# Layer-1 row staging ring `HP` widened from four to eight slots, with new slot numbering and store semaphores

A Trainium2 kernel in raw Bass, reviewed for correctness before it was run.

## The reference

~~~python
import numpy as np
import jax
import jax.numpy as jnp
def _softmax(x, axis=-1):
    return jax.nn.softmax(x, axis=axis)
def _gelu(x):
    return jax.nn.gelu(x, approximate=True)
def _silu(x):
    return jax.nn.silu(x)
def _sigmoid(x):
    return jax.nn.sigmoid(x)
def _layernorm(x, axis=-1, eps=1e-05):
    m = jnp.mean(x, axis=axis, keepdims=True)
    v = jnp.var(x, axis=axis, keepdims=True)
    return (x - m) / jnp.sqrt(v + eps)
def _scatter_add(tgt, idx, src, axis=0):
    return tgt.at[idx].add(src)
def _segment_sum(src, seg, n):
    return jax.ops.segment_sum(src, seg, n)
kernel_name = 'mk_adaln_d2_jaxref_r4_3f2461'
def setup_inputs(seed: int=0):
    np.random.seed(seed)
    _w = jnp.asarray
    def _L0_attn_setup():
        import jax, jax.numpy as jnp
        import numpy as np
        PI = float(np.pi)
        EPS = 1e-06
        key = jax.random.key(seed)
        k1, k2, k3, k4, k5 = jax.random.split(key, 5)
        B, T, D, H, Dh = (4, 1024, 256, 16, 64)
        def xavier(k, shape):
            fan_in, fan_out = (shape[-2], shape[-1])
            lim = float(np.sqrt(6.0 / (fan_in + fan_out)))
            return jax.random.uniform(k, shape, jnp.float32, -lim, lim)
        return {'query': jax.random.normal(k1, (B, T, D), jnp.float32), 'W_Q': xavier(k2, (H, D, 1)), 'W_K': xavier(k3, (H, D, 1)), 'W_V': xavier(k4, (H, D, Dh)), 'W_O': xavier(k5, (D, Dh, H))}
    _L0_attn_in = _L0_attn_setup()
    def _L0_ffn_setup():
        import jax, jax.numpy as jnp
        import numpy as np
        B, S, D, F, E, K = (4, 512, 256, 1024, 4, 2)
        key = jax.random.key(seed)
        k = jax.random.split(key, 6)
        x = jax.random.normal(k[0], (B, S, D), jnp.float32)
        router_w = jax.random.normal(k[1], (D, E), jnp.float32) * D ** (-0.5)
        router_b = jnp.zeros((E,), jnp.float32)
        w1 = jax.random.normal(k[2], (E, D, F), jnp.float32) * 0.02
        w3 = jax.random.normal(k[3], (E, D, F), jnp.float32) * 0.02
        w2 = jax.random.normal(k[4], (E, F, D), jnp.float32) * 0.02
        return {'x': x, 'router_w': router_w, 'router_b': router_b, 'w1': w1, 'w3': w3, 'w2': w2}
    _L0_ffn_in = _L0_ffn_setup()
    _L0_c = _w((lambda *s: np.random.randn(*s).astype(np.float32) * 0.05)(8, 256))
    _L0_wmod = _w((lambda *s: np.random.randn(*s).astype(np.float32) * 0.05)(256, 6 * 256) * 256 ** (-0.5))
    def _L1_attn_setup():
        import jax, jax.numpy as jnp
        import numpy as np
        H = 16
        G = 4
        DIM = 256
        HD = DIM // H // G
        key = jax.random.key(seed)
        k1, k2, k3 = jax.random.split(key, 3)
        x = jax.random.normal(k1, (8, 1024, DIM), dtype=jnp.float32)
        w_qkvw = jax.random.normal(k2, (DIM, 4 * DIM), dtype=jnp.float32) * 0.02
        w_out = jax.random.normal(k3, (DIM, DIM), dtype=jnp.float32) * 0.02
        return {'x': x, 'w_qkvw': w_qkvw, 'w_out': w_out}
    _L1_attn_in = _L1_attn_setup()
    def _L1_ffn_setup():
        import jax, jax.numpy as jnp
        import numpy as np
        B, S, H, FFN, E = (2, 512, 256, 1024, 8)
        key = jax.random.key(seed)
        k0, k1, k2, k3 = jax.random.split(key, 4)
        return {'hidden_states': jax.random.normal(k0, (B, S, H), dtype=jnp.float32), 'Wr': jax.random.normal(k1, (H, E), dtype=jnp.float32) * 0.02, 'br': jnp.zeros((E,), dtype=jnp.float32), 'W1': jax.random.normal(k2, (E, H, FFN), dtype=jnp.float32) * 0.02, 'W2': jax.random.normal(k3, (E, FFN, H), dtype=jnp.float32) * 0.02}
    _L1_ffn_in = _L1_ffn_setup()
    _L1_c = _w((lambda *s: np.random.randn(*s).astype(np.float32) * 0.05)(8, 256))
    _L1_wmod = _w((lambda *s: np.random.randn(*s).astype(np.float32) * 0.05)(256, 6 * 256) * 256 ** (-0.5))
    _d = {'L0_attn_query': _L0_attn_in['query'], 'L0_attn_W_Q': _L0_attn_in['W_Q'], 'L0_attn_W_K': _L0_attn_in['W_K'], 'L0_attn_W_V': _L0_attn_in['W_V'], 'L0_attn_W_O': _L0_attn_in['W_O'], 'L0_ffn_router_w': _L0_ffn_in['router_w'], 'L0_ffn_router_b': _L0_ffn_in['router_b'], 'L0_ffn_w1': _L0_ffn_in['w1'], 'L0_ffn_w3': _L0_ffn_in['w3'], 'L0_ffn_w2': _L0_ffn_in['w2'], 'L0_c': _L0_c, 'L0_wmod': _L0_wmod, 'L1_attn_w_qkvw': _L1_attn_in['w_qkvw'], 'L1_attn_w_out': _L1_attn_in['w_out'], 'L1_ffn_Wr': _L1_ffn_in['Wr'], 'L1_ffn_br': _L1_ffn_in['br'], 'L1_ffn_W1': _L1_ffn_in['W1'], 'L1_ffn_W2': _L1_ffn_in['W2'], 'L1_c': _L1_c, 'L1_wmod': _L1_wmod}
    _x0 = _d['L0_attn_query']
    _d['L0_attn_query'] = jax.random.normal(jax.random.fold_in(jax.random.key(seed), 1), (8, 512, 256), dtype=_x0.dtype)
    del _x0
    return _d
def reference(L0_attn_query, L0_attn_W_Q, L0_attn_W_K, L0_attn_W_V, L0_attn_W_O, L0_ffn_router_w, L0_ffn_router_b, L0_ffn_w1, L0_ffn_w3, L0_ffn_w2, L0_c, L0_wmod, L1_attn_w_qkvw, L1_attn_w_out, L1_ffn_Wr, L1_ffn_br, L1_ffn_W1, L1_ffn_W2, L1_c, L1_wmod):
    def _L0_attn_ref(query, W_Q, W_K, W_V, W_O):
        import jax, jax.numpy as jnp
        import numpy as np
        PI = float(np.pi)
        EPS = 1e-06
        q = jnp.einsum('btd,hdo->btho', query, W_Q)
        k = jnp.einsum('btd,hdo->btho', query, W_K)
        V = jnp.einsum('btd,hde->bthe', query, W_V)
        q = jnp.tanh(q) * (PI / 4)
        k = jnp.tanh(k) * (PI / 4)
        cos_k, sin_k = (jnp.cos(k), jnp.sin(k))
        cos_q, sin_q = (jnp.cos(q), jnp.sin(q))
        cos_KV = jnp.cumsum(cos_k * V, axis=1)
        sin_KV = jnp.cumsum(sin_k * V, axis=1)
        heads = cos_q * cos_KV + sin_q * sin_KV
        cos_K = jnp.cumsum(cos_k, axis=1)
        sin_K = jnp.cumsum(sin_k, axis=1)
        denom = cos_q * cos_K + sin_q * sin_K + EPS
        heads = heads / denom
        return jnp.einsum('deh,bthe->btd', W_O, heads)
    def _L0_ffn_ref(x, router_w, router_b, w1, w3, w2):
        import jax, jax.numpy as jnp
        import numpy as np
        B, S, D, F, E, K = (4, 512, 256, 1024, 4, 2)
        b, s, d = x.shape
        T = b * s
        e = router_w.shape[1]
        xf = x.reshape(T, d)
        logits = xf @ router_w + router_b
        probs = jax.nn.softmax(logits, axis=-1)
        top_p, top_i = jax.lax.top_k(probs, K)
        top_p = top_p / jnp.sum(top_p, axis=-1, keepdims=True)
        gates = jnp.zeros((T, e), xf.dtype).at[jnp.arange(T)[:, None], top_i].add(top_p)
        h = jax.nn.silu(jnp.einsum('td,edf->etf', xf, w1)) * jnp.einsum('td,edf->etf', xf, w3)
        expert_out = jnp.einsum('etf,efd->etd', h, w2)
        out = jnp.einsum('te,etd->td', gates, expert_out)
        return out.reshape(b, s, d)
    def _L1_attn_ref(x, w_qkvw, w_out):
        import jax, jax.numpy as jnp
        import numpy as np
        H = 16
        G = 4
        DIM = 256
        HD = DIM // H // G
        B, S, dim = x.shape
        qkvw = x @ w_qkvw
        chunks = jnp.split(qkvw, G, axis=-1)
        subs = [jnp.split(t, G, axis=-1) for t in chunks]
        q = jnp.concatenate([subs[i][0] for i in range(4)], axis=0)
        k = jnp.concatenate([subs[i][1] for i in range(4)], axis=0)
        v = jnp.concatenate([subs[i][2] for i in range(4)], axis=0)
        w = jnp.concatenate([subs[i][3] for i in range(4)], axis=0)
        def shp(t):
            return t.reshape(B * G, H, -1, HD).swapaxes(1, 2)
        q, k, v = (shp(q), shp(k), shp(v))
        w = w.reshape(B * G, H, -1, HD)
        scale = HD ** (-0.5)
        scores = q @ k.swapaxes(-2, -1) * scale
        attn = jax.nn.softmax(scores, axis=-1)
        o = (attn @ v).swapaxes(1, 2).reshape(B, S, dim)
        return o * w.reshape(B, S, dim) @ w_out
    def _L1_ffn_ref(hidden_states, Wr, br, W1, W2):
        import jax, jax.numpy as jnp
        import numpy as np
        B, S, H, FFN, E = (2, 512, 256, 1024, 8)
        b, s, h = hidden_states.shape
        x = hidden_states.reshape(-1, h)
        route = jax.nn.sigmoid(x @ Wr + br)
        max_prob = jnp.max(route, axis=1, keepdims=True)
        max_ind = jnp.argmax(route, axis=1)
        out = jnp.zeros_like(x)
        n_experts = Wr.shape[1]
        for e in range(n_experts):
            mask = (max_ind == e)[:, None].astype(x.dtype)
            y = jax.nn.gelu(x @ W1[e], approximate=False) @ W2[e]
            out = out + mask * y
        out = out * max_prob
        return out.reshape(b, s, h)
    x = L0_attn_query
    mod = (_silu(L0_c) @ L0_wmod).reshape(L0_c.shape[0], 6, 1, -1)
    sa, ca, ga, sb, cb, gb = (mod[:, 0], mod[:, 1], mod[:, 2], mod[:, 3], mod[:, 4], mod[:, 5])
    ga = (2 * (ga >= 0) - 1) * jnp.maximum(jnp.abs(ga), 0.25)
    gb = (2 * (gb >= 0) - 1) * jnp.maximum(jnp.abs(gb), 0.25)
    h = _layernorm(x, axis=-1) * (1 + ca) + sa
    x = x + ga * _L0_attn_ref(h, L0_attn_W_Q, L0_attn_W_K, L0_attn_W_V, L0_attn_W_O)
    h = _layernorm(x, axis=-1) * (1 + cb) + sb
    x = x + gb * _L0_ffn_ref(h, L0_ffn_router_w, L0_ffn_router_b, L0_ffn_w1, L0_ffn_w3, L0_ffn_w2)
    mod = (_silu(L1_c) @ L1_wmod).reshape(L1_c.shape[0], 6, 1, -1)
    sa, ca, ga, sb, cb, gb = (mod[:, 0], mod[:, 1], mod[:, 2], mod[:, 3], mod[:, 4], mod[:, 5])
    ga = (2 * (ga >= 0) - 1) * jnp.maximum(jnp.abs(ga), 0.25)
    gb = (2 * (gb >= 0) - 1) * jnp.maximum(jnp.abs(gb), 0.25)
    h = _layernorm(x, axis=-1) * (1 + ca) + sa
    x = x + ga * _L1_attn_ref(h, L1_attn_w_qkvw, L1_attn_w_out)
    h = _layernorm(x, axis=-1) * (1 + cb) + sb
    x = x + gb * _L1_ffn_ref(h, L1_ffn_Wr, L1_ffn_br, L1_ffn_W1, L1_ffn_W2)
    return x
_drawn_inputs = setup_inputs
def setup_inputs(seed=0):
    import zlib
    import numpy as np
    out = dict(_drawn_inputs(seed))
    spreads = {'L0_ffn_router_b': (0.0, 0.8), 'L1_ffn_br': (0.0, 0.8)}
    factors = {'L0_ffn_router_w': 8.0,
     'L0_ffn_w1': 8.0,
     'L0_ffn_w3': 8.0,
     'L0_ffn_w2': 8.0,
     'L1_attn_w_qkvw': 8.0,
     'L1_attn_w_out': 8.0,
     'L1_ffn_Wr': 3.664,
     'L1_ffn_W1': 3.486,
     'L1_ffn_W2': 3.4,
     'L1_c': 3.372,
     'L1_wmod': 3.383}
    for name, (base, spread) in spreads.items():
        noise = np.random.default_rng([zlib.crc32(name.encode()), seed]).standard_normal(out[name].shape)
        drawn = base * np.exp(spread * noise) if base else spread * noise
        out[name] = jnp.asarray(drawn.astype(out[name].dtype))
    for name, factor in factors.items():
        out[name] = (out[name] * factor).astype(out[name].dtype)
    return out
~~~

## The kernel before

This version passed the check below.

Parts that the change does not touch are left out, as marked.

~~~python
import math
import concourse.bass as bass
from concourse import mybir
fp32 = mybir.dt.float32
i32 = mybir.dt.int32
f16 = mybir.dt.float16
ALU = mybir.AluOpType
ACT = mybir.ActivationFunctionType
AX = mybir.AxisListType
B, S, D = 8, 512, 256
T = B * S
NT = T // 128
PI = math.pi
BIGW = 39680
HALVES = ((0, 0), (0, 1), (1, 0))
FLAT = "p a b -> p (a b)"
KONST = 14
SIGNALS = """konst silu cT_ps cT modc_ps modc modg gr_ps gr bn rs_v rs_a nmr xn xT_ps v_d hi lo qk_ps
w_hi w_lo th ck_hi ck_lo kc_ps dn V_ps kvf kva kv_hi kv_lo cum cum_b rd hd hdT_ps ht_hi ht_lo pr_ps yg cv_hi cv_lo
sc_ps sc hr hs_hi hs_hp hs_lo hT_ps hT hT_d lg_ps rw_hi rw_lo rt rt_a rt_p rt_ps it a1_a mp_ps
tn_ps hTc up_ps su um ut_hi ut_lo dn_ps y gt_ps gt
pp_ps gw_ps gw
# ... lines 23 to 49 left out
def program(nc, x_in, wqk_in, wv_in, wo_in, rw_in, rb_in, w1_in, w3_in, w2_in, c0_in, m0_in,
# ... lines 51 to 53 left out
    with ctx:
        def sb(name, shape, dt=fp32):
            return ctx.enter_context(nc.sbuf_tensor(name, shape, dt))
        def dram(name, shape, dt=fp32):
            return nc.dram_tensor(name, shape, dt, kind="Internal").ap()
        s = {n: ctx.enter_context(nc.semaphore(n)) for n in SIGNALS}
        def slots(name, n):
            return [ctx.enter_context(nc.semaphore(f"{name}{i}")) for i in range(n)]
# ... lines 62 to 68 left out
        X = sb("X", [128, NT, D])
        BIG = sb("BIG", [128, BIGW])
# ... lines 71 to 79 left out
        MC = sb("MC", [128, 2, 2, 8, 8], f16)
# ... lines 81 to 89 left out
        ps = [ctx.enter_context(nc.psum_tensor(f"ps{i}", [128, 512], fp32)) for i in range(8)]
# ... lines 91 to 120 left out
        CS = area(2, D, parts=8)
# ... lines 122 to 125 left out
        QC, QS, TH = area(NT, 32), area(NT, 32), area(NT, 32)
# ... lines 127 to 130 left out
        GB = area(8, D)
# ... lines 132 to 134 left out
        KVF = area.ring(2, 2, 1024)
        KVP = area.pairs(3, 2, 1024)
        TM = area.ring(2, 2, 1024)
        HT = area.pairs(2, 8, 128)
        SC = area.ring(2, 2 * D)
# ... lines 140 to 149 left out
        R_AFTER, R_SPLIT = 5, 6
# ... lines 151 to 156 left out
        PARTS = ((0, 0, 4), (0, 4, 12), (1, 0, 6), (1, 6, 12))
        A_TICKS = NT + 8
        T_PART, T_GATES, T_GB = 12, 15, (22, 23, 24, 25)
        T_ROUND, T_PIECES = (4, 14, 15, 18, 19), (5, 16, 24)
        T_TANH, T_KEYS, T_SUMS, T_VALUES = 25, 30, 31, (33, 35)
        AHEAD, C_FIRST = 8, 3
# ... lines 163 to 166 left out
        VR = [("v", 0, 0), ("v", 0, 1), ("v", 1, 0), ("v", 1, 1)]
# ... lines 168 to 173 left out
        WD, WG = [dram("WD0", [128, 4 * 3 * 4096], f16), dram("WD1", [128, 8 * 4096], f16)], dram("WG", [8 * 128, 4096], f16)
        class Moe:
            def __init__(self, l, E, CH, w_rt, b_rt, gated):
# ... lines 177 to 185 left out
                NS = self.NS
# ... lines 187 to 193 left out
                base = area.at
                self.RWf, self.RW, self.RB = area(2, E), area.pair(2, E), area(E)
                self.LG = area(NT, E)
                if l:
                    self.HR = area.ring(4, D)
                    self.HP = area.ring(4, 2, D, dt=f16)
                self.HTR = area.ring(2 if l else 3, 4, 128, dt=f16)
                assert not l or area.at <= 35968
                late_words = area.at
                self.MX, self.W3, self.PR = area(NT), area(NT, E), area(NT, E)
                self.AL = area(NT, E, dt=f16)
                self.OHs, self.WS = area(CH, NT, E), area(CH, NT, E)
                self.OH = [self.OHs[:, c] for c in range(CH)]
                self.SLs = area(CH, NT)
                self.dec, self.first = area(E), area(E, NT)
                self.CI, self.zz = area(E, NT), area(E)
                self.n_i = area(E).bitcast(i32)
                self.n_p, self.ends, self.bases = area(E), area(E), area(E)
                self.PS = area(NT, E)
# ... lines 213 to 253 left out
        PT, GT = dram("PT", [2 * T, 1]), dram("GT", [8, D])
        M = [Moe(0, 4, 2, rw_in, rb_in, True), Moe(1, 8, 1, wr_in, br_in, False)]
        WA, WB = dram("WA", [128, 4096], f16), dram("WB", [8, 128, 1024], f16)
        CV = [len(m.slabs) for m in M]
        C_HEADS, C_OUT = CV[1], CV[1] + 2
        N_CV = [CV[0], CV[1] + 10]
# ... lines 260 to 267 left out
        per_layer = {n: 0 for n in SIGNALS}
        for n, total in dict(sc_ps=8, hr=2 * NT, hs_hi=NT, hs_lo=NT, hT_ps=NT, hT=NT // 2, lg_ps=NT, rw_hi=1, rw_lo=1,
                             rt_a=1, rt_p=1, rt_ps=2, it=8, a1_a=4 * M[0].CH, mp_ps=4 * M[0].CH,
                             tn_ps=M[0].NG, hTc=M[0].NG, up_ps=8 * M[0].NG, su=4 * M[0].NG,
                             ut_hi=4 * M[0].NG, ut_lo=4 * M[0].NG, dn_ps=M[0].NS, y=M[0].NS,
                             cv_hi=CV[0], cv_lo=CV[0]).items():
            per_layer[n] = total
        rt_at = {}
        def at(l, n):
            return per_layer[n] if l else 0
        slot_base = {}
        for l in range(2):
            NS = M[l].NS
            slot_base[l] = dict(
                hi=[0] * 6 if l == 0 else [16 * len(range(k, M[0].NS, 4)) if k < 4 else 0 for k in range(6)],
                y=[0, 0] if l == 0 else [16 * len(range(k, M[0].NS, 2)) for k in range(2)],
                hb=0 if l == 0 else 128, r=0 if l == 0 else 32, ew=0 if l == 0 else 512,
                cv=0 if l == 0 else 16 * (CV[0] // 2), sv=0 if l == 0 else 32 * (CV[0] // 2))
        GB1 = Area(BIGW - 2048)(8, D)
        area = Area(0)
        HF = [area.pair(2, 2048)]
        KQ = area(16, 128)
        VT, WT = area.ring(3, 64, 16), area.ring(3, 16, 64)
        PB = area.ring(2, 4, 2, 256)
        aw_at = 2 * area.at
        Wq = area.pair(2, 1024)
        GW = Area(area.at).ring(2, 2, D)
        WUG = area.ring(2, 2, 2, D, dt=f16)
        assert area.at == 19 * 1024
        QT = [None, Area(area.at)(4, 2, 16, 16)]
        xnr, vr1 = area.ring(4, D), area.ring(4, 2, 128)
        SM = area.ring(4, 2, 16)
        negid, seld = area(128), area(32)
        assert area.at <= 4 * 3 * 2048
        PV = area.ring(2, 2, 16, 5, 16)
        OB = area.ring(2, 16, 16, 5)
        QT[0] = area(4, 2, 16, 16)
        OF = area(16, 64)
        assert area.at <= 32768
        area = Area(33792)
        OI, OIT = area.ring(2, D), area.ring(2, 2, 2, 128, dt=f16)
# ... lines 309 to 315 left out
        EB = (5, 7)
        OW = dram("OW", [T * 4, 64])
        OWv = OW.rearrange("(t p r) f -> t p (r f)", p=128, r=4)
        N_FIRST, N_SECOND, N_THIRD, N_FOURTH, N_FIFTH, N_PROJECT = 5, 6, 7, 8, 9, 14
        N_TICKS = NT + N_FIFTH + 1
        T_TURN, T_START = range(N_PROJECT + 16, N_PROJECT + 20), NT + 6
# ... lines 322 to 342 left out
        NQ = 64
        N_IN, N_LATE = 24, 28
# ... lines 345 to 358 left out
        O_TURN, O_OUT, O_MEASURE = range(3)
        def out_at(q, stage):
            return [n for n in range(N_LATE) if (13 + 2 * n if n < N_IN else 36 + n) + stage == q]
        L_TURN, L_LESS, L_OUT, L_MEASURE = 10, 11, 12, 16
        def late_at(t, stage):
            return [n for n in range(N_LATE, NT) if n - N_LATE + stage == t]
        LATE_RS = ((slice(0, 20), 24), (slice(24, 28), 24), (slice(20, 24), 28), (slice(28, 32), 32))
# ... lines 366 to 368 left out
        row_no_pool = [[sum(row_by_pool(l, r) for r in range(i + 1)) for i in range(NT)] for l in range(2)]
        def row_tile(l, n):
            return out_tile(n) if l else n
        def pm_by(q):
# ... lines 373 to 379 left out
        T_GW = (1, 2, 6, 10)
        def sync(e):
            sp = Lane(e)
            xv = x_in.rearrange("(t p) d -> p t d", p=128)
            def load_x(k, a, b):
                e.dma_start(X[:, a:b, :], xv[:, a:b, :]).then_inc(ld_x[k], 16)
            m0, m1 = (m.rearrange("(k p) n -> p k n", p=128) for m in (m0_in, m1_in))
            e.dma_start(CS[:, 0, :], c0_in).then_inc(ld_c, 16)
# ... lines 388 to 442 left out
            def weights_in(l, i):
                n = M[l].E * M[l].span // M[l].pieces
                for k in range(2):
                    sp.wait_ge(st_cv[k], slot_base[l]["sv"] + 32 * (CV[l] // 2))
                e.dma_start(BIG16[:, i * n:(i + 1) * n], WD[l][:, i * n:(i + 1) * n]).then_inc(ld_ew, 16)
            def router_in(l):
                m = M[l]
                e.dma_start(m.RWf, m.w_rt.rearrange("(k p) n -> p k n", p=128)).then_inc(ld_r, 16)
                e.dma_start(m.RB, m.b_rt.unsqueeze(0).broadcast_to([128, m.E])).then_inc(ld_r, 16)
            def rows_out(l, i):
                sp.wait_ge(s["hs_lo"], at(l, "hs_lo") + i + 1)
                if l == 0:
                    e.dma_start(M[0].HBv[:, i, :].rearrange("p (a t) -> p a t", a=4), turned[:, :, 128 * i:128 * i + 128]).then_inc(st_hb[i % 4], 16)
                else:
                    e.dma_start(M[1].HBv[:, row_tile(1, i), 0:2 * D], M[1].HP[i % 4].rearrange(FLAT)).then_inc(st_hb[i % 4], 16)
            def x_back(g):
                if g == 0:
                    sp.wait_ge(st_x, 16 * NT)
                    for k in range(2):
                        sp.wait_ge(st_y[k], 16 * len(range(k, M[0].NS, 2)))
                at4 = [v.rearrange("p (h b t) d -> p h b t d", h=2, b=4)[:, g // 4, :, g % 4, :] for v in (X, M[0].XDv)]
                e.dma_start(at4[0], at4[1]).then_inc(ld_m[g][0], 16)
            def x0_out(n):
                sp.wait_ge(s["yg"], 2 * n + 2)
                e.dma_start(M[0].XDv[:, n, :], X[:, n, :]).then_inc(st_x, 16)
            def gates_out(p):
                sp.wait_ge(s["gw"], p + 1)
                for b in (2 * p, 2 * p + 1):
                    e.dma_start(M[1].HBv[:, 4 * b:4 * b + 4, 2 * D:], bc(GW[p % 2].bitcast(f16)[:, b % 2, :], 1, 4)).then_inc(ld_w[p % 2], 16)
            def x_out(n):
                sp.wait_ge(s["wx"], n + 1)
# ... lines 474 to 491 left out
            for i in (13, 14):
                weights_in(0, i)
            sp.wait_ge(s["hT_ps"], NT)
            for k in range(4):
                sp.wait_ge(st_hb[k], 128)
            for i in range(11):
                weights_in(0, i)
            sp.wait_ge(s["gt"], 1)
            e.dma_start(GT, GB1[0:8, 0, :]).then_inc(ld_c, 16)
            sp.wait_ge(s["rt"], rt_at[0, "GV"])
            e.dma_start(PT.rearrange("(p n) o -> p (n o)", p=128), M[0].GVs.rearrange(FLAT)).then_inc(ld_c, 16)
            sp.wait_ge(s["rt"], rt_at[0, "yi"])
            for k in range(4):
                sp.wait_ge(st_hb[k], 128)
            for j in range(M[0].NS):
                if convert_at(j) is not None:
# ... lines 508 to 512 left out
            for k in range(2):
                sp.wait_ge(st_cv[k], slot_base[1]["sv"] + 32 * len(range(k, N_CV[1], 2)))
            e.dma_start(BIG16[:, aw_at:aw_at + 4096], WA).then_inc(ld_aw, 16)
            for g in range(3, NT // 4):
# ... lines 517 to 592 left out
            for k in range(2):
                sp.wait_ge(st_y[k], slot_base[1]["y"][k] + 16 * len(range(k, M[1].NS, 2)))
        def tensor(e):
            pe = Lane(e)
# ... lines 597 to 748 left out
            def rows_turn(n):
# ... lines 750 to 755 left out
                for kk in range(4):
                    m = e.transpose(bank16(1 + n % 3)[:, kk, :], turned[:, kk, 128 * n:128 * n + 128], ident16[:, :])
                m.then_inc(s["hT_ps"], 1)
            def logits(n):
                m_ = M[0]
# ... lines 761 to 776 left out
            def pre_tick(l, t):
                m_ = M[l]
                for k, i in steps(NT, 7, t):
                    if k == 6:
                        pe.wait_ge(s["rw_lo"], at(l, "rw_lo") + 1)
                        pe.wait_ge(s["hT"], at(l, "hT") + i + 1)
                        for kk in range(2):
                            for p, (a, w) in enumerate(HALVES):
                                m = mm(m_.lgp[:, row_tile(l, i), :], m_.HTR[i % 2][:, 2 * a + kk, :], m_.RW[w][:, kk, :],
                                       kk == 0 and p == 0, kk == 1 and p == 2)
                        m.then_inc(s["lg_ps"], 1)
                    if k == 4:
                        pe.wait_ge(s["hs_lo"], at(l, "hs_lo") + i + 1)
                        if i >= 2:
                            pe.wait_ge(s["hT"], at(l, "hT") + i - 1)
                        flat = m_.HP[i % 4].rearrange(FLAT)
                        for kk in range(4):
                            m = e.transpose(bank16(6 + i % 2)[:, kk, :], flat[:, kk * 128:(kk + 1) * 128], ident16[:, :])
                        m.then_inc(s["hT_ps"], 1)
                    if k == 0 and i % 4 == 2 and i // 4 < 7:
                        scale_rows(l, i // 4 + 1)
            def scale_rows(l, g):
                b = row_tile(l, 4 * g) // 4
                if g >= 2:
                    pe.wait_ge(s["hr"], at(l, "hr") + 8 * (g - 2) + 8)
# ... lines 802 to 842 left out
            def reg(l, j):
                regs.pop(j - 3, None)
                pe.wait_ge(s["rt"], rt_at[l, "ei"])
                pe.wait_ge(ld_ew, slot_base[l]["ew"] + 16 * M[l].pieces)
                regs[j] = e.value_load(M[l].ei[0:1, j:j + 1], min_val=0, max_val=(M[l].E - 1) * M[l].span)
            def weight(l, j, w, to, n):
# ... lines 849 to 910 left out
            def second_experts():
                l, m_ = 1, M[1]
                NS = m_.NS
                def turn(j):
                    if j >= 2:
                        pe.wait_ge(s["hTc"], at(l, "hTc") + j - 1)
                    pe.wait_ge(ld_hi[j % 6], slot_base[l]["hi"][j % 6] + 16 * (j // 6 + 1))
                    for k in range(4):
                        m = e.transpose(bank16(6 + j % 2)[:, k, :], m_.HIN[j % 6][:, k * 128:(k + 1) * 128], ident16[:, :])
# ... lines 920 to 1057 left out
            def out_less(n):
                pe.wait_ge(s["o_hi"], n + 1)
                mm(out_banks(n)[0], neg16[:, :], OIT[out_slot(n)[1]][:, 0].rearrange(FLAT), False, True).then_inc(s["o_ng"], 1)
            def out_project(n):
                o, ot, w = out_banks(n)[1], OIT[out_slot(n)[1]], out_weights(n // 4)
# ... lines 1063 to 1105 left out
        def vector(e):
# ... lines 1107 to 1135 left out
            def ahead(i):
                if i < NT:
                    dve.wait_ge(ld_x[x_slot(i)], 16)
                    moments(i, i)
                if i % 4 == 0 and 4 <= i <= NT:
# ... lines 1141 to 1254 left out
            def router_lo(l):
                m_ = M[l]
                dve.wait_ge(s["rw_hi"], at(l, "rw_hi") + 1)
                tt(m_.RW[1].rearrange(FLAT), m_.RWf.rearrange(FLAT), m_.RW[0].rearrange(FLAT), ALU.subtract).then_inc(s["rw_lo"], 1)
            def rows_copy(n):
                if n < NT:
                    dve.wait_ge(s["hT_ps"], n + 1)
                    if n >= 3:
                        dve.wait_ge(s["lg_ps"], n - 2)
# ... lines 1264 to 1293 left out
            def routing(l):
                m_ = M[l]
                E, CH, NS = m_.E, m_.CH, m_.NS
                LG, PR, MX, W3, GV, OH = m_.LG, m_.PR, m_.MX, m_.W3, m_.GV, m_.OH
                c = Serial(dve, s["rt"], rt_at.get((0, "qi"), 0) if l else 0)
                dve.wait_ge(s["lg_ps"], at(l, "lg_ps") + NT)
                dve.wait_ge(ld_r, slot_base[l]["r"] + 32)
                dve.wait_ge(s["hs_lo"], at(l, "hs_lo") + NT)
                n = c.next()
                tt(LG, m_.lgp, bc(m_.RB, 1, NT), ALU.add).then_inc(n, 1)
                if CH == 2:
                    n = c.next()
                    e.tensor_reduce(MX, LG, AX.X, ALU.max).then_inc(n, 1)
                    n = c.next()
                    tt(PR, LG, bc(MX, 2, E), ALU.subtract).then_inc(n, 1)
                    rt_at[l, "PR"] = c.n
                    dve.wait_ge(s["rt_a"], 1)
                else:
                    rt_at[l, "PR"] = c.n
                    dve.wait_ge(s["rt_a"], 2)
# ... lines 1314 to 1363 left out
                e.tensor_copy(m_.s_i, m_.SLs).then_inc(n, 1)
                n = c.next()
                e.tensor_scalar(m_.s_j, m_.s_i, 7, None, ALU.arith_shift_right).then_inc(n, 1)
                n = c.next()
                e.tensor_copy(m_.s_hi, m_.s_j).then_inc(n, 1)
                n = c.next()
                e.scalar_tensor_tensor(out=m_.s_lo, in0=m_.s_hi, scalar=-128.0, in1=m_.SLs, op0=ALU.mult, op1=ALU.add).then_inc(n, 1)
                at_s = c.n
                if l:
                    for k in range(4):
                        dve.wait_ge(st_hb[k], slot_base[l]["hb"] + 128)
                    dve.wait_ge(s["hT"], at(l, "hT") + NT)
                def experts_of_groups():
                    n = c.next()
                    tt(m_.cmp, bc(m_.ends, 1, m_.NG), bc(m_.it_g, 2, E), ALU.is_le).then_inc(n, 1)
                    n = c.next()
                    e.tensor_reduce(m_.ex, m_.cmp, AX.X, ALU.add).then_inc(n, 1)
                    n = c.next()
                    e.tensor_scalar(m_.ex, m_.ex, float(E - 1), float(m_.span), ALU.min, ALU.mult).then_inc(n, 1)
                    n = c.next()
# ... lines 1384 to 1474 left out
            def first_experts():
# ... lines 1476 to 1487 left out
                def out_weights_by_gate(c):
                    k = c - C_OUT
                    dve.wait_ge(ld_cv[c % 2], slot_base[1]["cv"] + 16 * (c // 2 + 1))
                    dve.wait_ge(s["gb"], 4)
                    w = shaped(m_.st[c % 2][:, 0:512], (2, D))
# ... lines 1493 to 1501 left out
                for k in range(4):
                    dve.wait_ge(st_hb[k], 128)
                for u in range(4 * m_.NG):
                    j, g = u // 4, u % 4
# ... lines 1506 to 1511 left out
                    gated(u)
                    if u % 2 and (convert_at(u // 2) or 0) >= C_OUT:
                        out_weights_by_gate(convert_at(u // 2))
                up_lo(4 * m_.NG - 1)
                down(m_.NS - 2)
                down(m_.NS - 1)
            def second_experts():
                l, m_ = 1, M[1]
                dve.wait_ge(s["rt"], rt_at[l, "PP"])
                for k in range(4):
                    dve.wait_ge(st_hb[k], slot_base[l]["hb"] + 128)
                def gated(j):
                    dve.wait_ge(s["dn_ps"], at(l, "dn_ps") + j + 1)
                    dve.wait_ge(ld_hi[j % 6], slot_base[l]["hi"][j % 6] + 16 * (j // 6 + 1))
                    if j >= 2:
                        dve.wait_ge(st_y[j % 2], slot_base[l]["y"][j % 2] + 16 * (j // 2))
                    e.scalar_tensor_tensor(out=m_.YO[j % 2], in0=ps[4 + j % 2][:, 0:256], scalar=m_.PP[:, j:j + 1],
                                           in1=m_.HIN[j % 6][:, 2 * D:].bitcast(fp32), op0=ALU.mult, op1=ALU.mult).then_inc(s["y"], 1)
                for j in range(m_.NS):
                    ut = m_.UPT[j % 2]
                    for hf in range(2):
                        dve.wait_ge(s["ut_hi"], at(l, "ut_hi") + 2 * j + hf + 1)
                        tt(ut[1][:, 4 * hf:4 * hf + 4, :].rearrange(FLAT), m_.UP[j % 2][:, 512 * hf:512 * hf + 512],
                           ut[0][:, 4 * hf:4 * hf + 4, :].rearrange(FLAT), ALU.subtract).then_inc(s["ut_lo"], 1)
                    if j:
                        gated(j - 1)
# ... lines 1538 to 1636 left out
        def scalar(e):
            act = Lane(e)
            def copy(o, i):
                return e.activation(o, i, ACT.Copy)
            def root(n, var, dev):
# ... lines 1642 to 1648 left out
            def weight_hi(n):
                pair, a, b = weights0[(n + 1) // 2]
                act.wait_ge(ld_w[min(n, 1)], 32 if n else 16)
                cut = slice((n + 1) % 2 * 1024, (n + 1) % 2 * 1024 + 1024) if n else slice(0, 64)
                copy(pair[0].rearrange(FLAT)[:, cut], wst[:, a:b][:, cut]).then_inc(s["w_hi"], 1)
            def keys(h, step):
                cut = slice(16 * h, 16 * h + 16)
# ... lines 1656 to 1663 left out
                else:
                    for j, src in ((0, QC), (1, QS)):
                        act.wait_ge(s["th"], 3 * h + 2 + j)
                        copy(cks[:, 0, j, cut], src[:, cut, 16:32]).then_inc(s["ck_hi"], 1)
            def xnorm(n):
                act.wait_ge(s["nmr"], n // 4 + 1)
# ... lines 1670 to 1674 left out
            for t in range(A_TICKS):
# ... lines 1676 to 1679 left out
                if t - 1 in T_GB:
                    p = T_GB.index(t - 1)
                    act.wait_ge(s["gr_ps"], p + 1)
                    copy(GB[:, 2 * p:2 * p + 2, :].rearrange(FLAT), ps[1 + p % 2][:, :]).then_inc(s["gr"], 1)
                if T_TANH <= t < T_TANH + 3:
                    keys(0, t - T_TANH)
                for k, n in steps(NT, 9, t):
                    if k == 4:
                        act.wait_ge(s["v_d"], 2 * n + 2)
                        copy(hTh[:, :, n * 128:(n + 1) * 128], vr0[n % 5]).then_inc(s["hi"], 1)
                    if k == 0:
                        xnorm(n)
# ... lines 1692 to 1702 left out
            def spread_hi(i):
                for hf in ((1, 0) if by_act(i) else (0, 1)):
                    for j in range(2):
# ... lines 1706 to 1708 left out
                        if i >= 3:
# ... lines 1710 to 1712 left out
                            else:
                                act.wait_ge(s["cum_b"], r - r // 4 + 1)
                        copy(KVP[i % 3][0][:, j, cut], KVF[i % 2][:, j, cut]).then_inc(s["kv_hi"], 1)
            def scale_rows(b):
                act.wait_ge(s["sc_ps"], b + 1)
                if b >= 2:
                    act.wait_ge(s["hr"], 8 * (b - 2) + 8)
                copy(SC[b % 2], ps[4 + vr_no["s", b, 0] % 2][:, :]).then_inc(s["sc"], 1)
            def rows_hi(n):
                act.wait_ge(s["hr"], 2 * n + 2)
                copy(turned[:, 0:2, 128 * n:128 * n + 128], HR0[n % 4].rearrange("p (k t) -> p k t", k=2)).then_inc(s["hs_hi"], 1)
            def heads_hi(i):
                for q in range(2):
                    act.wait_ge(s["hdT_ps"], 2 * i + q + 1)
                    if i >= 2:
                        act.wait_ge(s["pr_ps"], i - 1)
                    copy(HT[i % 2][0][:, 4 * q:4 * q + 4, :], ps[6 + q][:, :].rearrange("p (j n) -> p j n", j=4)).then_inc(s["ht_hi"], 1)
            def convert(l, c):
                if l and c >= C_OUT:
                    act.wait_ge(s["wug"], c - C_OUT + 1)
                else:
                    act.wait_ge(ld_cv[c % 2], slot_base[l]["cv"] + 16 * (c // 2 + 1))
                if c >= 2:
                    act.wait_ge(st_cv[c % 2], slot_base[l]["sv"] + 32 * (c // 2))
                st, pr = (M[0].st, M[0].hv) if l else (cv_st, cv_pr)
                w = cv_width(l, c)
                copy(pr[c % 2][0][:, 0:w], st[c % 2][:, 0:w]).then_inc(s["cv_hi"], 1)
            spread_hi(0)
            for step in range(3):
# ... lines 1742 to 1759 left out
            def router_hi(l):
                act.wait_ge(ld_r, slot_base[l]["r"] + 32)
                copy(M[l].RW[0].rearrange(FLAT), M[l].RWf.rearrange(FLAT)).then_inc(s["rw_hi"], 1)
            def rows_copy(n):
                act.wait_ge(s["hT_ps"], n + 1)
                if n >= 3:
                    act.wait_ge(s["lg_ps"], n - 2)
                copy(M[0].HTR[n % 3], bank16(1 + n % 3)).then_inc(s["hT"], 1)
            router_hi(0)
            rows_hi(26)
# ... lines 1770 to 1779 left out
            def pre_tick(l, t):
                m_ = M[l]
                for k, i in steps(NT, 7, t):
                    if k == 5:
                        act.wait_ge(s["hT_ps"], at(l, "hT_ps") + i + 1)
                        if i >= 2:
                            act.wait_ge(s["lg_ps"], at(l, "lg_ps") + i - 1)
                        copy(m_.HTR[i % 2], bank16(6 + i % 2)).then_inc(s["hT"], 1)
                    if k == 2 and not row_by_pool(l, i):
                        act.wait_ge(s["hr"], at(l, "hr") + 2 * i + 2)
                        if i >= 4:
                            act.wait_ge(st_hb[i % 4], slot_base[l]["hb"] + 16 * (i // 4))
                            act.wait_ge(s["hT_ps"], at(l, "hT_ps") + i - 3)
                        copy(m_.HP[i % 4][:, 0, :], m_.HR[i % 4]).then_inc(s["hs_hi"], 1)
            def routing(l):
                m_ = M[l]
                act.wait_ge(s["rt"], rt_at[l, "PR"])
                if m_.CH == 2:
                    e.activation(m_.PR, m_.PR, ACT.Exp).then_inc(s["rt_a"], 1)
                    act.wait_ge(s["gt_ps"], 1)
                    copy(GB1[0:8, 0, :], ps[5][0:8, 0:256]).then_inc(s["gt"], 1)
                else:
                    e.activation(m_.PR, m_.LG, ACT.Sigmoid).then_inc(s["rt_a"], 1)
# ... lines 1803 to 1807 left out
                if l == 0:
                    act.wait_ge(s["modc_ps"], 4)
                    copy(modT[:, 1, :, :], pc).then_inc(s["modc"], 1)
            def first_experts():
                m_ = M[0]
                def turn(j):
                    act.wait_ge(s["tn_ps"], j + 1)
                    if j >= 2:
                        act.wait_ge(s["up_ps"], 8 * (j - 1))
                    copy(m_.HTT[j % 2], bank_pair(6 + j % 2)).then_inc(s["hTc"], 1)
                def up(u):
                    act.wait_ge(s["up_ps"], 2 * u + 1)
# ... lines 1820 to 1822 left out
                def up_hi(u):
                    j, g = u // 4, u % 4
                    act.wait_ge(s["um"], u + 1)
                    if j >= 2:
                        act.wait_ge(s["dn_ps"], 2 * j - 2)
                    copy(m_.UPT[j % 2][0][:, 2 * g:2 * g + 2, :].rearrange(FLAT), m_.UP[u % 2]).then_inc(s["ut_hi"], 1)
                act.wait_ge(s["rt"], rt_at[0, "yi"])
                for k in range(4):
                    act.wait_ge(st_hb[k], 128)
                turn(0)
                for u in range(4 * m_.NG):
# ... lines 1834 to 1839 left out
                    if u in (1, 2):
                        act.wait_ge(ld_c, 64)
                        for p in (2 * u - 2, 2 * u - 1):
                            act.wait_ge(s["gb_ps"], p + 1)
                            copy(GB1[:, 2 * p:2 * p + 2, :].rearrange(FLAT), ps[4 + p % 2][:, :]).then_inc(s["gb"], 1)
                    if u % 2 and convert_at(u // 2) is not None:
                        convert(1, convert_at(u // 2))
                up_hi(4 * m_.NG - 1)
            def second_experts():
                l, m_ = 1, M[1]
                NS = m_.NS
                def turn(j):
                    act.wait_ge(s["tn_ps"], at(l, "tn_ps") + j + 1)
                    if j >= 3:
                        act.wait_ge(s["up_ps"], at(l, "up_ps") + 2 * (j - 2))
                    copy(m_.HTT[j % 3], bank16(6 + j % 2)).then_inc(s["hTc"], 1)
                def up(j, hf):
                    idx = 2 * j + hf
                    act.wait_ge(s["up_ps"], at(l, "up_ps") + idx + 1)
                    if j >= 2:
                        act.wait_ge(s["ut_lo"], at(l, "ut_lo") + idx - 3)
                    e.activation(m_.UP[j % 2][:, hf * 512:hf * 512 + 512], ps[idx % 4][:, :], ACT.Gelu).then_inc(s["su"], 1)
                def up_hi(j, hf):
                    act.wait_ge(s["su"], at(l, "su") + 2 * j + hf + 1)
                    if j >= 2:
                        act.wait_ge(s["dn_ps"], at(l, "dn_ps") + j - 1)
                    copy(m_.UPT[j % 2][0][:, 4 * hf:4 * hf + 4, :].rearrange(FLAT), m_.UP[j % 2][:, hf * 512:hf * 512 + 512]).then_inc(s["ut_hi"], 1)
                act.wait_ge(s["rt"], rt_at[l, "yi"])
                for k in range(4):
                    act.wait_ge(st_hb[k], slot_base[l]["hb"] + 128)
                turn(0)
                turn(1)
                for j in range(NS):
                    up(j, 0)
                    up_hi(j, 0)
                    up(j, 1)
                    if j + 2 < NS:
                        turn(j + 2)
                    up_hi(j, 1)
            routing(0)
            first_experts()
            def merge_tick(t):
                if t in T_GW:
                    p = T_GW.index(t)
                    act.wait_ge(s["gw_ps"], p + 1)
                    if p >= 2:
                        act.wait_ge(ld_w[p % 2], (16, 32)[p % 2] + 32)
                    copy(GW[p % 2].rearrange(FLAT), ps[p % 2][:, :]).then_inc(s["gw"], 1)
                n = t - N_PROJECT
                if 0 <= n < 16:
                    project(0, n)
                n = t - N_FOURTH
                if 0 <= n < NT:
                    by, k = vr_by(n)
                    act.wait_ge(s[by], k)
                    copy(place1(HF[n // 16][0], n), vr1[n % 4].rearrange("p k (h t) -> p k h t", h=4)).then_inc(s["n_hi"], 1)
                n = t - N_THIRD
                if 0 <= n < NT and n % 2:
# ... lines 1898 to 1916 left out
            def project(c, h):
# ... lines 1918 to 1921 left out
                if c >= 3:
                    act.wait_ge(s["fin"], 2 * (c - 3) + 2)
                copy(KQ[:, h, :], ps[n % 2][:, 0:128]).then_inc(s["qk"], 1)
                copy(VT[c % 3][:, :, h], ps[n % 2][:, 128:192]).then_inc(s["qk"], 1)
                copy(WT[c % 3][:, h, :], ps[n % 2][:, 192:256]).then_inc(s["qk"], 1)
            def turn_qk(c, bs):
                for b in bs:
# ... lines 1929 to 1932 left out
                    if c >= 2:
                        act.wait_ge(s["pm"], pm_p[8 * (c - 2) + 7])
                    copy(QT[c % 2][:, b].rearrange("p s f h -> p (s f h)"), ps[(20 * c + 16 + b) % 2][:, :]).then_inc(s["qt"], 1)
            def powers(q):
                if q >= NQ:
# ... lines 1938 to 1951 left out
            def out_hi(n):
                act.wait_ge(s["o_ps"], n + 1)
                if n >= 2:
                    act.wait_ge(s["pd_ps"], n - 1)
                copy(OIT[out_slot(n)[1]][:, 0].rearrange(FLAT), out_banks(n)[0]).then_inc(s["o_hi"], 1)
            def out_lo(n):
                act.wait_ge(s["o_ng"], n + 1)
                copy(OIT[out_slot(n)[1]][:, 1].rearrange(FLAT), out_banks(n)[0]).then_inc(s["o_lo"], 1)
            def out_x(n):
                act.wait_ge(s["pd_ps"], n + 1)
                copy(X[:, out_tile(n), :], out_banks(n)[1]).then_inc(s["wx"], 1)
            powers(0)
            powers_beside(0)
# ... lines 1965 to 2003 left out
        def gpsimd(e):
# ... lines 2005 to 2028 left out
            def weight_lo(n, piece):
                pair, a, b = weights0[n]
                pool.wait_ge(s["w_hi"], 2 * n + piece // 4 if n else 1)
                cut = slice(256 * piece, 256 * piece + 256) if n else slice(0, 64)
                tt(pair[1].rearrange(FLAT)[:, cut], wst[:, a:b][:, cut], pair[0].rearrange(FLAT)[:, cut], ALU.subtract).then_inc(s["w_lo"], 1)
            def gates(l, step):
                m = modT[:, l, 4:12, :]
# ... lines 2036 to 2082 left out
            def rows_lo(n):
                pool.wait_ge(s["hs_hi"], n + 1)
                cut = slice(128 * n, 128 * n + 128)
                tt(turned[:, 2:4, cut], HR0[n % 4].rearrange("p (k t) -> p k t", k=2), turned[:, 0:2, cut], ALU.subtract).then_inc(s["hs_lo"], 1)
# ... lines 2087 to 2090 left out
                    rows_lo(i - R_SPLIT)
                if i + 2 < NT:
                    spread_lo(i + 2)
                if C_FIRST <= i < C_FIRST + CV[0]:
                    convert(0, i - C_FIRST)
            def pre_tick(l, t):
                m_ = M[l]
                for st, i in steps(NT, 7, t):
                    if st == 2:
                        hp = m_.HP[i % 4]
                        if row_by_pool(l, i):
                            pool.wait_ge(s["hr"], at(l, "hr") + 2 * i + 2)
                            if i >= 4:
                                pool.wait_ge(st_hb[i % 4], slot_base[l]["hb"] + 16 * (i // 4))
                                pool.wait_ge(s["hT_ps"], at(l, "hT_ps") + i - 3)
                            e.tensor_copy(hp[:, 0, :], m_.HR[i % 4]).then_inc(s["hs_hp"], 1)
                            pool.wait_ge(s["hs_hp"], row_no_pool[l][i])
                        else:
                            pool.wait_ge(s["hs_hi"], at(l, "hs_hi") + row_no_act[l][i])
                        tt(hp[:, 1, :], m_.HR[i % 4], hp[:, 0, :], ALU.subtract).then_inc(s["hs_lo"], 1)
            def routing(l):
                m_ = M[l]
                NS = m_.NS
                iota(m_.dec, [[-1, m_.E]], m_.E, 0).then_inc(s["it"], 1)
# ... lines 2115 to 2150 left out
            def first_experts():
                m_ = M[0]
                for r in range(4):
                    pool.wait_ge(st_hb[r], 128)
                for t in range(4):
                    fetch(0, t)
# ... lines 2157 to 2177 left out
                pool.wait_ge(s["rt"], rt_at[1, "wi"])
                if j >= 3:
                    pool.wait_ge(s["up_ps"], at(1, "up_ps") + 2 * (j - 2))
                e.indirect_dma_start(m_.W1[j % 3], None, WG, bass.IndirectOffsetOnAxis(m_.wi[:, j:j + 1], 0)).then_inc(ld_u[j % 3], 16)
            def second_experts():
                NS = M[1].NS
                for k in range(2):
                    pool.wait_ge(st_cv[k], slot_base[1]["sv"] + 32 * len(range(k, N_CV[1], 2)))
                fetch_weights(0)
                for r in range(4):
                    pool.wait_ge(st_hb[r], slot_base[1]["hb"] + 128)
                fetch(1, 0)
                fetch(1, 1)
                fetch_weights(1)
                fetch(1, 2)
                fetch_weights(2)
                for j in range(NS):
                    if j + 3 < NS:
                        fetch(1, j + 3)
                        fetch_weights(j + 3)
# ... lines 2198 to 2286 left out
def kernel(**inputs):
# ... lines 2288 to 2292 left out
    args = [nc.dram_tensor(k, v.shape, mybir.dt.from_np(v.dtype), kind="ExternalInput").ap() for k, v in arrays.items()]
    out = nc.dram_tensor("out_0", (T + 39 * 128, D), fp32, kind="ExternalOutput").ap()
# ... lines 2295 to 2298 left out
~~~

## The change

The change gives the layer-1 row pipeline eight `HP` staging slots instead of four, so that writing a row no longer waits for the store and transpose of the row four earlier. The four extra slots lie over the start of the routing scratch, which is idle while rows are being made. `row_slot` places rows 24 to 27, the last users of the shared words, ahead of rows 28 to 31, so their stores have time to drain before routing. Completion of the extra slots' stores is counted on `ld_x[0..3]`, and every layer-1 wait for stored rows goes through `row_stored` and `rows_stored`.

~~~diff
--- before.py
+++ after.py
@@ -199,8 +199,10 @@
                     self.HP = area.ring(4, 2, D, dt=f16)
                 self.HTR = area.ring(2 if l else 3, 4, 128, dt=f16)
                 assert not l or area.at <= 35968
                 late_words = area.at
+                if l:
+                    self.HP += Area(area.at).ring(4, 2, D, dt=f16)
                 self.MX, self.W3, self.PR = area(NT), area(NT, E), area(NT, E)
                 self.AL = area(NT, E, dt=f16)
                 self.OHs, self.WS = area(CH, NT, E), area(CH, NT, E)
                 self.OH = [self.OHs[:, c] for c in range(CH)]
@@ -274,8 +276,15 @@
             per_layer[n] = total
         rt_at = {}
         def at(l, n):
             return per_layer[n] if l else 0
+        def row_slot(i):
+            return (i + 4) % 8
+        def row_stored(i, n):
+            k = row_slot(i)
+            return (st_hb[k], 128 + 16 * n) if k < 4 else (ld_x[k - 4], 32 + 16 * n)
+        def rows_stored(l):
+            return [row_stored(i, 4) for i in range(8)] if l else [(st_hb[k], 128) for k in range(4)]
         slot_base = {}
         for l in range(2):
             NS = M[l].NS
             slot_base[l] = dict(
@@ -453,9 +462,9 @@
                 sp.wait_ge(s["hs_lo"], at(l, "hs_lo") + i + 1)
                 if l == 0:
                     e.dma_start(M[0].HBv[:, i, :].rearrange("p (a t) -> p a t", a=4), turned[:, :, 128 * i:128 * i + 128]).then_inc(st_hb[i % 4], 16)
                 else:
-                    e.dma_start(M[1].HBv[:, row_tile(1, i), 0:2 * D], M[1].HP[i % 4].rearrange(FLAT)).then_inc(st_hb[i % 4], 16)
+                    e.dma_start(M[1].HBv[:, row_tile(1, i), 0:2 * D], M[1].HP[row_slot(i)].rearrange(FLAT)).then_inc(row_stored(i, 0)[0], 16)
             def x_back(g):
                 if g == 0:
                     sp.wait_ge(st_x, 16 * NT)
                     for k in range(2):
@@ -788,9 +797,9 @@
                     if k == 4:
                         pe.wait_ge(s["hs_lo"], at(l, "hs_lo") + i + 1)
                         if i >= 2:
                             pe.wait_ge(s["hT"], at(l, "hT") + i - 1)
-                        flat = m_.HP[i % 4].rearrange(FLAT)
+                        flat = m_.HP[row_slot(i)].rearrange(FLAT)
                         for kk in range(4):
                             m = e.transpose(bank16(6 + i % 2)[:, kk, :], flat[:, kk * 128:(kk + 1) * 128], ident16[:, :])
                         m.then_inc(s["hT_ps"], 1)
                     if k == 0 and i % 4 == 2 and i // 4 < 7:
@@ -1300,8 +1309,11 @@
                 dve.wait_ge(ld_r, slot_base[l]["r"] + 32)
                 dve.wait_ge(s["hs_lo"], at(l, "hs_lo") + NT)
                 n = c.next()
                 tt(LG, m_.lgp, bc(m_.RB, 1, NT), ALU.add).then_inc(n, 1)
+                if l:
+                    for i in range(24, 28):
+                        dve.wait_ge(*row_stored(i, 4))
                 if CH == 2:
                     n = c.next()
                     e.tensor_reduce(MX, LG, AX.X, ALU.max).then_inc(n, 1)
                     n = c.next()
@@ -1369,10 +1381,10 @@
                 n = c.next()
                 e.scalar_tensor_tensor(out=m_.s_lo, in0=m_.s_hi, scalar=-128.0, in1=m_.SLs, op0=ALU.mult, op1=ALU.add).then_inc(n, 1)
                 at_s = c.n
                 if l:
-                    for k in range(4):
-                        dve.wait_ge(st_hb[k], slot_base[l]["hb"] + 128)
+                    for w in rows_stored(l):
+                        dve.wait_ge(*w)
                     dve.wait_ge(s["hT"], at(l, "hT") + NT)
                 def experts_of_groups():
                     n = c.next()
                     tt(m_.cmp, bc(m_.ends, 1, m_.NG), bc(m_.it_g, 2, E), ALU.is_le).then_inc(n, 1)
@@ -1517,10 +1529,10 @@
                 down(m_.NS - 1)
             def second_experts():
                 l, m_ = 1, M[1]
                 dve.wait_ge(s["rt"], rt_at[l, "PP"])
-                for k in range(4):
-                    dve.wait_ge(st_hb[k], slot_base[l]["hb"] + 128)
+                for w in rows_stored(l):
+                    dve.wait_ge(*w)
                 def gated(j):
                     dve.wait_ge(s["dn_ps"], at(l, "dn_ps") + j + 1)
                     dve.wait_ge(ld_hi[j % 6], slot_base[l]["hi"][j % 6] + 16 * (j // 6 + 1))
                     if j >= 2:
@@ -1786,12 +1798,12 @@
                             act.wait_ge(s["lg_ps"], at(l, "lg_ps") + i - 1)
                         copy(m_.HTR[i % 2], bank16(6 + i % 2)).then_inc(s["hT"], 1)
                     if k == 2 and not row_by_pool(l, i):
                         act.wait_ge(s["hr"], at(l, "hr") + 2 * i + 2)
-                        if i >= 4:
-                            act.wait_ge(st_hb[i % 4], slot_base[l]["hb"] + 16 * (i // 4))
-                            act.wait_ge(s["hT_ps"], at(l, "hT_ps") + i - 3)
-                        copy(m_.HP[i % 4][:, 0, :], m_.HR[i % 4]).then_inc(s["hs_hi"], 1)
+                        if i >= 8:
+                            act.wait_ge(*row_stored(i, i // 8))
+                            act.wait_ge(s["hT_ps"], at(l, "hT_ps") + i - 7)
+                        copy(m_.HP[row_slot(i)][:, 0, :], m_.HR[i % 4]).then_inc(s["hs_hi"], 1)
             def routing(l):
                 m_ = M[l]
                 act.wait_ge(s["rt"], rt_at[l, "PR"])
                 if m_.CH == 2:
@@ -1864,10 +1876,10 @@
                     if j >= 2:
                         act.wait_ge(s["dn_ps"], at(l, "dn_ps") + j - 1)
                     copy(m_.UPT[j % 2][0][:, 4 * hf:4 * hf + 4, :].rearrange(FLAT), m_.UP[j % 2][:, hf * 512:hf * 512 + 512]).then_inc(s["ut_hi"], 1)
                 act.wait_ge(s["rt"], rt_at[l, "yi"])
-                for k in range(4):
-                    act.wait_ge(st_hb[k], slot_base[l]["hb"] + 128)
+                for w in rows_stored(l):
+                    act.wait_ge(*w)
                 turn(0)
                 turn(1)
                 for j in range(NS):
                     up(j, 0)
@@ -2096,14 +2108,14 @@
             def pre_tick(l, t):
                 m_ = M[l]
                 for st, i in steps(NT, 7, t):
                     if st == 2:
-                        hp = m_.HP[i % 4]
+                        hp = m_.HP[row_slot(i)]
                         if row_by_pool(l, i):
                             pool.wait_ge(s["hr"], at(l, "hr") + 2 * i + 2)
-                            if i >= 4:
-                                pool.wait_ge(st_hb[i % 4], slot_base[l]["hb"] + 16 * (i // 4))
-                                pool.wait_ge(s["hT_ps"], at(l, "hT_ps") + i - 3)
+                            if i >= 8:
+                                pool.wait_ge(*row_stored(i, i // 8))
+                                pool.wait_ge(s["hT_ps"], at(l, "hT_ps") + i - 7)
                             e.tensor_copy(hp[:, 0, :], m_.HR[i % 4]).then_inc(s["hs_hp"], 1)
                             pool.wait_ge(s["hs_hp"], row_no_pool[l][i])
                         else:
                             pool.wait_ge(s["hs_hi"], at(l, "hs_hi") + row_no_act[l][i])
@@ -2183,10 +2195,10 @@
                 NS = M[1].NS
                 for k in range(2):
                     pool.wait_ge(st_cv[k], slot_base[1]["sv"] + 32 * len(range(k, N_CV[1], 2)))
                 fetch_weights(0)
-                for r in range(4):
-                    pool.wait_ge(st_hb[r], slot_base[1]["hb"] + 128)
+                for w in rows_stored(1):
+                    pool.wait_ge(*w)
                 fetch(1, 0)
                 fetch(1, 1)
                 fetch_weights(1)
                 fetch(1, 2)
~~~

## The check

The check is the build for the chip, then a run in the instruction-level simulator with its race detector on. The run must end, and the outputs must be finite and agree with the reference within bounds. The ways it can end:

A. it passes
B. a data race: two accesses to the same memory (SBUF, PSUM or DRAM) that nothing orders, a PSUM bank conflict among them
C. a semaphore race: a wait that different increments can meet, or an increment or clear that is not ordered with a wait and can change what the wait sees
D. deadlock or hang: instructions wait on each other for ever, whether the build finds the cycle, the simulator stops, or the run times out
E. NaN or inf turns up in an output or on the way
F. wrong values: finite, but they differ from the reference by more than the check allows
G. a read of memory that was never written or still holds another tile's data, or an access out of bounds
H. the build refuses the kernel: no space, an operand or instruction that the hardware rules do not allow, or a check of the builder such as low-precision accumulation
I. the chip stops the program with an error

## The review, before the run

**Shared memory (highest risk).** `self.HP += Area(area.at).ring(4, 2, D, dt=f16)` does not advance `area`, so slots 4 to 7 share words with what is allocated next.
- Each slot is 512 f16, or 256 words. Counted from `late_words`, the four slots are 0–255, 256–511, 512–767 and 768–1023.
- With NT=32, E=8 and CH=1, the scratch is `MX` 0–31, `W3` 32–287, `PR` 288–543, `AL` 544–671, `OHs` 672–927 and `WS` 928–1183.
- `PR` therefore covers most of `HP[5]` and the start of `HP[6]`.
- `dec`, which Pool's iota writes early, begins at 1216 and is clear.

The last rows in these slots are 24 to 27, since `(i + 4) % 8` gives 4 to 7. Each slot has three kinds of reader: Pool's subtract, PE's transposes, and SP's store.

By the LG add, the Pool and PE reads are ordered. DVE waits `hs_lo` for NT and `lg_ps` for NT, and the logits depend on `hT`, which depends on the transposes. The store's read has ended when its own semaphore arrives.

DVE's protection is `for i in range(24, 28): dve.wait_ge(*row_stored(i, 4))`, placed after `tt(LG, ...).then_inc(n, 1)`. That covers everything DVE writes from there on, and anything another engine does on a later `rt` value.

**ACT is the exception.** Layer 1 sets `rt_at[l, "PR"] = c.n`, which is the count of the LG add itself. ACT's `routing` waits only for that value, then runs `e.activation(m_.PR, m_.LG, ACT.Sigmoid)`. DVE signals the LG add before its new waits, so ACT inherits nothing from them.

ACT's own waits in `pre_tick` are `row_stored(i, i // 8)`. For rows 24 to 27 that is `n=3`, meaning rows 16 to 19 have been stored. Pool's waits reach no further. Rows 28 to 31 wait on `st_hb`, for rows 20 to 23.

Nothing visible orders ACT's write of `PR` after the DMA reads of row 25 (`HP[5]`) and row 26 (`HP[6]`). Those stores may well finish several ticks earlier in time, so values could come out right, but no semaphore says so. Before the change, `PR` had its own words and the early signal was harmless.

**Semaphore counts.** Each slot carries four rows.
- `st_hb[k]` goes from 128 (eight layer-0 stores) to 192, and `row_stored(i, 4)` asks for 192.
- `ld_x` goes from an assumed 32 to 96, and the wait asks for 96.
- The base of 32 needs a second 16 on each of `ld_x[0..3]` besides `load_x`. `x_back` increments `ld_m[g][0]`, which could be these semaphores, but the definition is not shown. If the base were 16, the run would hang.
- All visible layer-1 `st_hb` + 128 waits were converted: DVE twice, ACT once, Pool once. Layer 0 still gets 128 in `rows_stored`.

**Slot reuse during the rows.** Row i waits for `i // 8` stores and for `hT_ps` at `i - 7`, which is row i−8's transpose. Both are exact. Rows Pool subtracts but ACT copies inherit this through `hs_hi`. Two stores on one semaphore are separated by that wait.

**Index agreement.** SP, PE, ACT and Pool all use `row_slot(i)`. `HR` stays at `i % 4` and `HTR` at `i % 2`, with their guards untouched. PSUM banks 6 and 7 keep their `hT` waits.

**First use of the extra slots.** Rows 0 to 3 write with no wait. That needs the words above `late_words` to be free of late attention buffers. The 35968 assertion does not cover the new 1024 words, and the addresses are hidden.

**Numerics, shapes and reads.** These are unchanged. Both halves of each slot are written before they are read.

The least trusted place is ACT's `PR` write against the stores of rows 25 and 26.

Chances: A 14%, B 74%, C 3%, D 5%, E 0%, F 1%, G 1%, H 2%, I 0%.

Forecast: B.

## The result

The version failed with a data race.

~~~text
RaceCondition: Single-core race (core 0)
WRITE(BIG) without proper synchronization with prior op READ(BIG) that updates ld_x1 to 96, but this WRITE only waited on ld_x1 >= 80. The prior op is SDMA packets on HWDGE queue of SP (qSPDynamicHW) engines 0,1,2,3,4,5,6,7,8,9,10,11,12,13,14,15 (#479 on engine 0).
Prior Instruction I-4916 :  SP DMACopy wait:S[hs_lo]>=58 out=[dt.float16@HB1_set+2752512:[[1024, 128], [1, 512]]] in=[dt.float16@BIG_set+72214:[[79360, 128], [1, 512]]] queue=qSPDynamicHW mode=Copy oob_is_err=True cce_op=AluOpType.bypass single_packet=False ant_dge_precooked=True  update:S[ld_x1]+=16
Current Instruction I-11418 : ACT Activation wait:S[rt]>=78 out=[dt.float32@BIG_set+36139:[[39680, 128], [1, 256]]] in=[dt.float32@BIG_set+33035:[[39680, 128], [1, 256]], 0, 1, 0] func=ActivationFunctionType.Sigmoid  update:S[rt_a]++1
~~~

## The repair

A later version passed the same check. Against the failing version:

~~~diff
--- before.py
+++ after.py
@@ -1302,23 +1302,23 @@
                                            op0=ALU.mult, op1=ALU.add).then_inc(s["hr"], 1)
             def routing(l):
                 m_ = M[l]
                 E, CH, NS = m_.E, m_.CH, m_.NS
                 LG, PR, MX, W3, GV, OH = m_.LG, m_.PR, m_.MX, m_.W3, m_.GV, m_.OH
                 c = Serial(dve, s["rt"], rt_at.get((0, "qi"), 0) if l else 0)
                 dve.wait_ge(s["lg_ps"], at(l, "lg_ps") + NT)
                 dve.wait_ge(ld_r, slot_base[l]["r"] + 32)
                 dve.wait_ge(s["hs_lo"], at(l, "hs_lo") + NT)
-                n = c.next()
-                tt(LG, m_.lgp, bc(m_.RB, 1, NT), ALU.add).then_inc(n, 1)
                 if l:
                     for i in range(24, 28):
                         dve.wait_ge(*row_stored(i, 4))
+                n = c.next()
+                tt(LG, m_.lgp, bc(m_.RB, 1, NT), ALU.add).then_inc(n, 1)
                 if CH == 2:
                     n = c.next()
                     e.tensor_reduce(MX, LG, AX.X, ALU.max).then_inc(n, 1)
                     n = c.next()
                     tt(PR, LG, bc(MX, 2, E), ALU.subtract).then_inc(n, 1)
                     rt_at[l, "PR"] = c.n
                     dve.wait_ge(s["rt_a"], 1)
                 else:
                     rt_at[l, "PR"] = c.n
~~~

## Which parts matter

Each of these was run through the same check:

- only the part of the repair at lines 1311 to 1312 (from `n = c.next()`) of the failing version: failed with a data race, as before
- only the part of the repair at lines 1316 to 1316 (from `if CH == 2:`) of the failing version: passed the check

## Why

**What shares memory.** `self.HP += Area(area.at).ring(4, 2, D, dt=f16)` places four more slots at `area.at` without advancing `area`. The routing scratch `MX, W3, PR` is then allocated over the same words.

The message gives the addresses. The DMA's source starts at f16 element 72214 of `BIG`, which is fp32 word 36107. It covers 512 f16, so words 36107 to 36362. The Sigmoid writes 256 words from 36139, so 36139 to 36394. The two share 224 words.

The gap to the start of the scratch fits the allocation. `HP[5]` begins 256 words after `late_words` and `PR` begins 288 words after it. Both give `late_words` = 35851.

**Which store.** The DMA waits for `hs_lo` >= 58. Layer 1 waits for `at(l, "hs_lo") + i + 1` = 32 + i + 1, so i = 25. `row_slot(25)` is 5, and `row_stored` puts slot 5 on `ld_x[1]`. Its fourth store raises that semaphore to 32 + 16·4 = 96.

**Which wait is missing.** The message says that the write had waited only for `ld_x1 >= 80`. That is `row_stored(25, 3)`, the wait made before slot 5 is filled for row 25. It covers row 17's store and not row 25's.

DVE does wait for 96, in `for i in range(24, 28): dve.wait_ge(*row_stored(i, 4))`. That loop stands after `tt(LG, m_.lgp, bc(m_.RB, 1, NT), ALU.add).then_inc(n, 1)`. In layer 1 the next statement is `rt_at[l, "PR"] = c.n`, the count of that add. ACT's `routing` waits for that `rt` value and runs `e.activation(m_.PR, m_.LG, ACT.Sigmoid)`.

The order on DVE is therefore: add, signal `rt`, wait for the stores. ACT is released at the second step, so the third orders nothing for it. DVE's waits for `hs_lo` and `lg_ps` cover Pool's and PE's use of the slot, but not the DMA's read.

**The repair.** It moves the add, with its `c.next()`, below the four waits. The store's completion then releases DVE, DVE's add raises `rt`, and `rt` releases ACT. That is a real chain between the DMA's read and the write, so it cures the fault and does not only silence the check.

The runs of the parts show which half counts.
- The removal of the early add alone failed with a data race as before. The add is then gone from both layers. In layer 1 `c.n` should read as the value it had on entry, so ACT's wait would carry nothing of the store waits; that run's own message is not shown.
- The added add after the waits alone passed. The add then runs twice, and `rt_at[l, "PR"]` takes the count of the second, which comes after the waits. Removing the first add only drops a repeated computation.

**Not settled.** `PR` also reaches 32 words into `HP[6]`, row 26's slot. The tool named only row 25. The body of `Serial` is left out, so the reading of `c.n` rests on how it is used and on these runs. Waits by ACT itself for rows 25 and 26 before the Sigmoid should also do; that was not run.

## On a chip

The hazard is real on a chip too: if the Sigmoid ran before row 25's store had read its slot, probabilities would go out to `HB1` in place of most of that row's data, with no error named for it. This rests on the code and on the Trainium skill's page "DMA: Bandwidth & Descriptors", by which the full completion count is the ordering a kernel author has. Whether the store would ever be that late is shown by nothing here.

## The review in hindsight

The review was right in both letter and cause. The deciding step was to ask what the signal that releases ACT carries: "DVE signals the LG add before its new waits, so ACT inherits nothing from them." It came after laying out the scratch in words, which put `PR` over most of `HP[5]`. The message bears out that layout to the word.

The review also worked out that the waits before filling the slots for rows 24 to 27 reach only `n=3`. With a base of 32 that is 80, the value in the message.

It left the base of 32 on `ld_x` open, because the second increment's definition is among the omitted lines. The message's 96 confirms it for `ld_x[1]`. Its doubt about the first use of the extra slots is answered only by passing runs: the repaired version and the part that adds the second add. No real flaw shows.

## What to carry to other kernels

When a buffer is laid over another, list every engine that writes the new tenant and follow the semaphore value that releases each one back to its increment. A wait on one engine protects another only if it stands before an instruction whose increment the other waits for, directly or through a chain of such waits; here the add after the waits passed and the add before them raced. A wait made before a slot is refilled covers the store of its previous contents, so the last round's stores are not covered by these waits and must be ordered before the words are written again. A DMA's read of its source is ordered by its own completion semaphore, not by the semaphores of engines that read the same slot.
